# A change to a kernel

A Trainium2 kernel in raw Bass. Each change is traced through the code before it is run; then its result is given, and at the end why.

## The inputs

From the reference program:

~~~python
kernel_name = 'mk_prb_d1_jaxref_r4_b0a03f'
~~~

The reference program's inputs, by name, type and shape:

~~~text
L0_attn_x: float32 [1, 4096, 256]
L0_attn_Wq: float32 [256, 256]
L0_attn_Wk: float32 [256, 256]
L0_attn_Wv: float32 [256, 256]
L0_ffn_gate_w: float32 [8, 256]
L0_ffn_gate_b: float32 [8]
L0_ffn_w1: float32 [8, 256, 352]
L0_ffn_b1: float32 [8, 352]
L0_ffn_w3: float32 [8, 256, 352]
L0_ffn_b3: float32 [8, 352]
L0_ffn_w2: float32 [8, 352, 256]
L0_ffn_b2: float32 [8, 256]
L0_ffn_sw1: float32 [256, 352]
L0_ffn_sb1: float32 [352]
L0_ffn_sw3: float32 [256, 352]
L0_ffn_sb3: float32 [352]
L0_ffn_sw2: float32 [352, 256]
L0_ffn_sb2: float32 [256]
~~~

## The kernel

This version passes the check below. Parts that the changes do not touch are left out, as marked.

~~~python
import concourse.bass as bass
from concourse import mybir
from contextlib import ExitStack
T = 4096
D = 256
H = 16
HD = D // H
E = 8
NS = E + 1
F = 352
P = 128
EPS = 1e-5
NT = T // P
QC = 512
CH = 256
NCH = T // QC
TPC = QC // P
TPU = CH // P
DT = D // P
NJ = 2 * DT
NP_ = 2
SROW = 3 * HD
ROWS = SROW + NP_
SHIFT = 2 * HD
HALF = P // 2
ENERGY_SCALE = 1.0 / 16.0
BOUND_LIMIT = 40.0 * 16.0
SB = 3
NPB = 8
SETTLE = 10
QCH = 4
KB = 4
KTB = NT // KB
GS = 2 * NT
GH = 2 * GS
SWEEPS = 2 * H
VC = HD + 1
VW = 32
FT = [128, 128, 96]
VE = D + E
HEAD0_K = 8 * 16
HEAD_K = 4 * 16
HEAD_Q = 16 * 16
TOP = 2
ST = (TOP * T + E * (CH - 1)) // CH
SH = T // CH
UNITS = SH + ST
SA = 8
SZ = SA + ST
FIRST_VALUES = 12
FIRST_GROUPS = 2 * FIRST_VALUES + 3
UNIT_VALUES = 18
UNIT_GROUPS = 2 * UNIT_VALUES
TANH_AT = 39
JOINS = 5
SCATTERS = 3
LATE_LOADS = {0: 2, 1: 3, 3: 4, 6: 5, 11: 6, 16: 7}
BL = 32
NB_ = QC // BL
ROW_LOADS = 4
W13 = 2 * DT * F
W2C = 3 * D
GB = 3
GATHER_FROM = FIRST_GROUPS + SZ * UNIT_GROUPS + 24
GATHER_STEP = 3
X_LOADS = (0, 4, 8, 16, 24, NT)
WARM = 20
FIRST = NCH // 2
XRING = 4
PAIRS = NT // 2
SIDE_PAIR = 5
LATE_PAIR = 10
INNER = PAIRS - 2
LN_GROUPS = ((0, 4), (4, 8), (8, 12), (12, 16), (16, 24), (24, NT))
LN_LOAD = (0, 1, 2, 2, 3, 4)
def shared(u):
    return u < SA or SZ <= u < UNITS
def routed(u):
    return SA <= u < SZ
def width(u):
    return min(CH, BL * (SZ - u)) if routed(u) else CH
def part_of_tokens(u):
    return u if u < SA else u - ST
def unit_start(u):
    return FIRST_GROUPS + u * UNIT_GROUPS
def shared_loads(u):
    return sum(1 for v in range(u + 1) if shared(v) and v % 2 == u % 2)
def key_job(c):
    return 4 * c if c < FIRST else 4 * FIRST + DT * (c - FIRST)
def query_job(c):
    return 4 * c + DT if c < FIRST else 4 * FIRST + DT * c
def pair_bank(n):
    if n >= INNER:
        return 6
    if n < LATE_PAIR:
        return 0 if n < SIDE_PAIR else 4
    return 2 * ((n - LATE_PAIR) % 3)
def late_bank(m):
    return 2 + m % 3
def score_buffer(turn, g):
    return (turn * GH + g) % SB
def prob_slot(g):
    return g % NPB
def layer_program(nc, x, wqT, wkT, wvT, gT, gate_b, w1, w3, w2, b13, b2, ident, hones, prefix, ones, steps_c, out):
# ... lines 105 to 109 left out
    ALU = mybir.AluOpType
    ACT = mybir.ActivationFunctionType
    AX = mybir.AxisListType.X
    ds = bass.ds
    ctx = ExitStack()
    with ctx:
        def sb(name, shape, dt):
            return ctx.enter_context(nc.sbuf_tensor(name, shape, dt))
        def sem(name):
            return ctx.enter_context(nc.semaphore(name))
        qk_parts = nc.dram_tensor("qk_parts", (NP_, 2 * D, T), f32, kind="Internal").ap()
        qshift_parts = nc.dram_tensor("qshift_parts", (NP_, H, T), f32, kind="Internal").ap()
        xnT_rows = nc.dram_tensor("xnT_rows", (D, T), f32, kind="Internal").ap()
        slot_x = nc.dram_tensor("slot_x", (ST * CH, D), f32, kind="Internal").ap()
        slot_y = nc.dram_tensor("slot_y", (ST * CH, D), f32, kind="Internal").ap()
# ... lines 125 to 158 left out
        with ExitStack() as fallback:
            q_every = fallback.enter_context(nc.sbuf_tensor("q_every", [P, T], f32r))
            q_tile = fallback.enter_context(nc.sbuf_tensor("q_tile", [P, P], f32r))
        with ExitStack() as front:
            first_cols = front.enter_context(nc.sbuf_tensor("first_cols", [P, 3072], f32))
            wqk_lo = front.enter_context(nc.sbuf_tensor("wqk_lo", [P, 2, DT, D], f32r))
            wqk_hi = front.enter_context(nc.sbuf_tensor("wqk_hi", [P, 2, DT, D], f32r))
            wvg_lo = front.enter_context(nc.sbuf_tensor("wvg_lo", [P, DT, VE], f32r))
            wvg_hi = front.enter_context(nc.sbuf_tensor("wvg_hi", [P, DT, VE], f32r))
# ... lines 168 to 171 left out
        with ExitStack() as stage:
            x_parts = stage.enter_context(nc.sbuf_tensor("x_parts", [P, XRING * 2 * DT * QC], f32r))
            part_a = stage.enter_context(nc.sbuf_tensor("part_a", [P, 2 * NP_ * DT * QC], f32))
            x_full = stage.enter_context(nc.sbuf_tensor("x_full", [P, 2 * DT * QC], f32))
            part_q = stage.enter_context(nc.sbuf_tensor("part_q", [P, NP_ * DT * QC], f32))
# ... lines 177 to 195 left out
        sq = pflat[:, 2048:3072].bitcast(bf16).rearrange("p (w i n) -> p w i n", w=2, i=DT)
        wqk = part_q[:, 0:2 * DT * D].rearrange("p (w t n) -> p w t n", w=2, t=DT)
        wvg = part_q[:, 2 * DT * D:2 * DT * D + DT * VE].rearrange("p (t n) -> p t n", t=DT)
        qnorm = pflat[:, 6208:6208 + QC]
        spart = pflat[:, 6720:6720 + NP_ * QC].bitcast(f32r).rearrange("p (s n) -> p s n", s=NP_)
# ... lines 201 to 216 left out
        PS = ctx.enter_context(nc.psum_tensor("PS", [P, 8 * QC], f32))
        def bank(b, n=1):
            return PS[:, b * QC:(b + n) * QC]
# ... lines 220 to 233 left out
        s_sq = sem("s_sq")
        s_res = sem("s_res")
        s_kst = [sem("s_kst0"), sem("s_kst1")]
        s_qst = [sem("s_qst0"), sem("s_qst1")]
        s_qlate = [sem(f"s_qlate{i}") for i in range(NCH - FIRST)]
        s_wh = sem("s_wh")
        s_wl = sem("s_wl")
        s_vwh = sem("s_vwh")
        s_vwl = sem("s_vwl")
        s_xh = sem("s_xh")
        s_xl = sem("s_xl")
# ... lines 245 to 335 left out
        N_CONST = 4
        N_CONST2 = 6
        def stored(c):
            return (c // 2 + 1) * (16 * NP_)
        F_BANK = 6
        O_BANK = 7
        def f_half(w):
            return PS[:, F_BANK * QC + w * CH:F_BANK * QC + (w + 1) * CH]
        q_cols = qk_parts.rearrange("s p (w c i r n) -> s p w c i r n", w=2, c=QCH, i=2, r=2)
        shift_cols = qshift_parts.rearrange("s h (w c i r n) -> s h w c i r n", w=2, c=QCH, i=2, r=2)
        def load_q_rows(queue, h, sweep, landed):
            for r in range(2):
                for i in range(2):
                    dst = q_ring[r * HALF:r * HALF + ROWS, sweep, i * QC:(i + 1) * QC].bitcast(f32)
                    for s in range(2):
                        queue.dma_start(dst[s * HD:(s + 1) * HD], q_cols[s, ds(h * HD, HD), sweep, :, i, r, :]).then_inc(landed, 16)
                    queue.dma_start(dst[SHIFT + NP_:ROWS], q_cols[0, ds(h * HD, HD), sweep, :, i, r, :]).then_inc(landed, 16)
        def load_q_shift(queue, h, sweep, landed):
            for r in range(2):
                for i in range(2):
                    dst = q_ring[r * HALF + SHIFT:r * HALF + SHIFT + NP_, sweep, i * QC:(i + 1) * QC].bitcast(f32)
                    queue.dma_start(dst, shift_cols[:, ds(h, 1), sweep, :, i, r, :].rearrange("s h c n -> (s h) c n")).then_inc(landed, 16)
        def store_shift(queue, half):
            rows = slice(half * HALF, (half + 1) * HALF)
            cols = slice(half * T // 2, (half + 1) * T // 2)
            for s in range(NP_):
                queue.wait_ge(s_s1, NP_ * half + s + 1)
                queue.dma_start(qshift_parts[s, :, cols].rearrange("h (c t) -> c h t", c=FIRST), spart[rows, s, :].bitcast(f32)).then_inc(s_sst[half], 16)
        block = ctx.enter_context(nc.Block())
        @block.sync
        def _(sp):
            def load_x(i):
                lo, hi = X_LOADS[i], X_LOADS[i + 1]
                sp.dma_start(resid[:, lo:hi, :], x_v[:, lo:hi, :]).then_inc(s_x[i], 16)
            load_x(0)
            for w, src in enumerate((wqT, wkT)):
                sp.dma_start(wqk[:, w, :, :], src.rearrange("(t p) n -> p t n", p=P)).then_inc(s_const, 16)
            sp.dma_start(ident_sb[:, :], ident).then_inc(s_const, 16)
            load_x(1)
            sp.dma_start(hones_sb[:, :, :], hones).then_inc(s_const, 16)
            load_x(2)
            sp.dma_start(wvg[:, :, 0:D], wvT.rearrange("(t p) n -> p t n", p=P)).then_inc(s_const2, 16)
            sp.dma_start(wvg[:, :, D:VE], gT.rearrange("(t p) n -> p t n", p=P)).then_inc(s_const2, 16)
            load_x(3)
            load_x(4)
# ... lines 381 to 384 left out
            def load_k_chunk(n):
                for r in range(2):
                    dst = k_stack[r * HALF:r * HALF + ROWS, n * QC:(n + 1) * QC].bitcast(f32)
                    sp.dma_start(dst[0:SHIFT],
                                 qk_parts[0, D:D + HD, n * QC:(n + 1) * QC].unsqueeze(0).to_broadcast([2, HD, QC])).then_inc(s_k[n // 2], 16)
                    sp.dma_start(dst[SHIFT + NP_:ROWS], qk_parts[1, D:D + HD, n * QC:(n + 1) * QC]).then_inc(s_k[n // 2], 16)
            def load_k_rows(h, i):
                cols = slice(i * KTB * P, (i + 1) * KTB * P)
                for r in range(2):
                    dst = k_stack[r * HALF:r * HALF + ROWS, cols].bitcast(f32)
                    sp.dma_start(dst[0:SHIFT],
                                 qk_parts[0, ds(D + h * HD, HD), cols].unsqueeze(0).to_broadcast([2, HD, KTB * P])).then_inc(s_k[i], 16)
                    sp.dma_start(dst[SHIFT + NP_:ROWS], qk_parts[1, ds(D + h * HD, HD), cols]).then_inc(s_k[i], 16)
            x_rows = xnT_rows.rearrange("(t p) n -> p t n", p=P)
            def store_keys(c):
                for s, ready in enumerate((s_hi, s_res)):
                    sp.wait_ge(ready, key_job(c) + DT)
                    sp.dma_start(store_v[s][:, DT:2 * DT, c * QC:(c + 1) * QC], key_part[c % 2][:, s, :, :].bitcast(f32)).then_inc(s_kst[c % 2], 16)
            def store_queries(c):
                for s, ready in enumerate((s_hi, s_res)):
                    sp.wait_ge(ready, query_job(c) + DT)
                    landed = s_qst[c % 2] if c < FIRST else s_qlate[c - FIRST]
                    sp.dma_start(store_v[s][:, 0:DT, c * QC:(c + 1) * QC], query_part[c][:, s, :, :].bitcast(f32)).then_inc(landed, 16)
# ... lines 408 to 454 left out
            def expert_of(u):
                if shared(u):
                    return 0
                if u == SA:
                    sp.wait_ge(s_pos, 2)
                return sp.value_load(tile_slot[0:1, u - SA:u - SA + 1], min_val=1, max_val=E)
            def load_up(u):
                sp.wait_ge(s_w13, u)
                if u >= 2:
                    sp.wait_ge(s_prod, 3 * (u - 1))
                slot = expert_of(u)
                sp.dma_start(w13_raw[:, 0, :, :], w1[ds(slot, 1), :, :].rearrange("e (t p) n -> p (e t) n", p=P)).then_inc(s_w13r, 16)
                sp.dma_start(w13_raw[:, 1, :, :], w3[ds(slot, 1), :, :].rearrange("e (t p) n -> p (e t) n", p=P)).then_inc(s_w13r, 16)
                sp.dma_start(bias_sb[:, u % 2, :], b13[ds(slot, 1), :, :].rearrange("e p n -> (e p) n")).then_inc(s_b[u % 2], 16)
            def load_down(u):
                if u == 0:
                    sp.wait_ge(s_wz, 1)
                else:
                    sp.wait_ge(s_w2, u)
                slot = expert_of(u)
                sp.dma_start(w2_raw[:, 0:2, :], w2[ds(slot, 1), 0:2 * P, :].rearrange("e (t p) n -> p (e t) n", p=P)).then_inc(s_w2r, 16)
                sp.dma_start(w2_raw[0:FT[2], 2, :], w2[ds(slot, 1), 2 * P:F, :].rearrange("e p n -> (e p) n")).then_inc(s_w2r, 16)
                sp.dma_start(w2_raw[FT[2]:FT[2] + 1, 2, :], b2[ds(slot, 1), :]).then_inc(s_w2r, 16)
# ... lines 478 to 486 left out
            def next_queries(h, sweep):
                sp.wait_ge(s_scores, h * GH + (sweep + 1) * GS + sweep * SETTLE)
                load_q_rows(sp, h + 1, sweep, s_q[sweep])
                load_q_shift(sp, h + 1, sweep, s_q[sweep])
            def next_keys(h, i):
                sp.wait_ge(s_scores, h * GH + GS + 2 * KTB * (i + 1) + (SETTLE if i == KB - 1 else 0))
                load_k_rows(h + 1, i)
            def zero_rows(lo, hi):
                for i in range(lo, hi):
                    sp.wait_ge(s_scores, 10 + i)
                    sp.dma_start(slot_x[i * CH:(i + 1) * CH, :].rearrange("(p a) d -> p (a d)", p=P), zeros[:, :]).then_inc(s_zst, 16)
# ... lines 498 to 541 left out
        def _(pe):
# ... lines 543 to 549 left out
            def turn_first():
                for t in range(TPC):
                    pe.wait_ge(s_first, t + 1)
                    for dt in range(DT):
                        last = pe.transpose(bank(dt)[:, t * P:(t + 1) * P], xn[:, 0, t, dt * P:(dt + 1) * P], ident_sb[:, :])
                last.then_inc(s_tr, 1)
                turned[0] += 1
# ... lines 557 to 568 left out
            def first_project(w, i):
                for dt in range(DT):
                    pe.wait_ge(s_xt, dt + 1)
                    cols = xfull[:, 0, dt, :]
                    if w == 0:
                        cols = cols.rearrange("p (t j r) -> p j t r", t=TPC, j=QCH)
                    last = pe.matmul(bank(4 - 2 * w + i), wqk[:, w, dt, i * P:(i + 1) * P], cols, start=(dt == 0), stop=(dt == DT - 1))
                last.then_inc(s_qk, 1)
            def project(c, w, i, b):
                cols = slice(i * P, (i + 1) * P)
                def moving(buf, dt):
                    return buf[:, dt, :] if w else buf[:, dt, :].rearrange("p (t j r) -> p j t r", t=TPC, j=QCH)
                hi, lo = xh[c % XRING], xl[c % XRING]
                for dt in range(DT):
                    pe.wait_ge(s_xh, DT * c + dt + 1)
                    pe.matmul(bank(b), wqk_hi[:, w, dt, cols], moving(hi, dt), start=(dt == 0), stop=False)
                    pe.matmul(bank(b), wqk_lo[:, w, dt, cols], moving(hi, dt), start=False, stop=False)
                pe.wait_ge(s_xl, c + 1)
                for dt in range(DT):
                    last = pe.matmul(bank(b), wqk_hi[:, w, dt, cols], moving(lo, dt), start=False, stop=(dt == DT - 1))
                last.then_inc(s_qk, 1)
            def keys(c, i):
                if c == 1 and i == 0:
                    pe.wait_ge(s_wl, 1)
                pe.wait_ge(s_res, key_job(c - 1) + i + 1)
                project(c, 1, i, 2 + i)
            def queries(c, i):
                pe.wait_ge(s_res, query_job(c - 1) + i + 1)
                project(c, 0, i, 4 + i)
            def late_queries(c, i):
                m = (c - FIRST) * DT + i
                pe.wait_ge(s_res, key_job(NCH - 1) + m + 1 if m < DT else query_job(FIRST) + m - 2)
                if m == 2:
                    pe.wait_ge(s_vc, LATE_PAIR)
                project(c, 0, i, late_bank(m))
            def key_norms(c):
                pe.wait_ge(s_sq, key_job(c) + DT)
                own = slice(P - H - H * c, 2 * P - H - H * c)
                for dt in range(DT):
                    last = pe.matmul(bank(7), hones_b[:, dt, own], sq[:, 1, dt, :],
                                     start=(c == 0 and dt == 0), stop=(c == NCH - 1 and dt == DT - 1))
                last.then_inc(s_nk, 1)
            def query_norms(c):
                pe.wait_ge(s_sq, query_job(c) + DT)
                own = slice(P - H - H * c, 2 * P - H - H * c)
                for dt in range(DT):
                    last = pe.matmul(bank(6 if c < FIRST else 5), hones_b[:, dt, own], sq[:, 0, dt, :],
                                     start=(c % FIRST == 0 and dt == 0), stop=(c % FIRST == FIRST - 1 and dt == DT - 1))
                last.then_inc(s_nq, 1)
            def value_rows(n):
                if n == 0:
                    pe.wait_ge(s_vwl, 1)
                if n < SIDE_PAIR or n == LATE_PAIR:
                    pe.wait_ge(s_xt, DT * turned[0])
# ... lines 623 to 635 left out
                for i in range(2):
                    c, t = (2 * n + i) // TPC, (2 * n + i) % TPC
                    rows = slice(t * P, (t + 1) * P)
                    for dt in range(DT):
                        dst = bank(pair_bank(n) + i)[:, 0:VE]
                        pe.matmul(dst, xh[c % XRING][:, dt, rows], wvg_hi[:, dt, :], start=(dt == 0), stop=False)
                        pe.matmul(dst, xh[c % XRING][:, dt, rows], wvg_lo[:, dt, :], start=False, stop=False)
                        last = pe.matmul(dst, xl[c % XRING][:, dt, rows], wvg_hi[:, dt, :], start=False, stop=(dt == DT - 1))
                last.then_inc(s_v, 1)
                paired[0] = n + 1
# ... lines 646 to 751 left out
            def up(u, j, w):
                n = 0
                for dt in range(DT):
                    for a, b in ((w13_hi, x_hi), (w13_hi, x_lo), (w13_lo, x_hi)):
                        last = pe.matmul(f_half(w)[0:FT[j], 0:width(u)], a[u % 2][:, w, dt, j * P:j * P + FT[j]],
                                         b[:, dt * CH:dt * CH + width(u)], start=(n == 0), stop=(n == 3 * DT - 1))
                        n += 1
                return last
# ... lines 760 to 795 left out
            def next_scores(count):
                for n in range(issued[0], issued[0] + count):
                    if n < SB:
                        pe.wait_ge(s_vc, INNER)
                    if n >= SB:
                        pe.wait_ge(s_exp, n - SB + 1)
                        issued[2] = max(issued[2], n - SB + 1)
                    if n < H * GH:
                        scores(n // GH, n // GH, n % GH)
                issued[0] += count
            def next_values(count):
                for m in range(issued[1], issued[1] + count):
                    if issued[2] < 2 * m + 2:
                        pe.wait_ge(s_exp, 2 * m + 2)
                        issued[2] = 2 * m + 2
                    values(m // GS, m // NT % 2, m % NT)
                issued[1] += count
            def count_choices():
                pe.wait_ge(s_prod, 2)
                pe.wait_ge(s_mask, 1)
                cm = chosen[:, :, :].rearrange("p t e -> p (t e)")
                pe.matmul(bank(F_BANK)[:, 0:NT * E], prefix_sb[:, :], cm, start=True, stop=True)
                pe.matmul(bank(F_BANK)[:, NT * E:2 * NT * E], ones_sb[:, :], cm, start=True, stop=True).then_inc(s_pre, 1)
            def unit(u):
                next_scores(2)
                up_both(u, 0)
                next_scores(2)
                next_values(2)
                next_scores(3)
                up_both(u, 1)
                next_scores(2)
                next_values(2)
                next_scores(3)
                next_values(2)
                next_scores(3)
                next_values(2)
                next_scores(3)
                if u == 0:
                    count_choices()
                down_tile(u - 1, 0)
                down_tile(u - 1, 1)
                next_scores(3)
                next_values(2)
                next_scores(3)
                next_values(2)
                next_scores(3)
                up_both(u, 2)
                next_scores(2)
                next_values(2)
                next_scores(3)
                next_values(2)
                next_scores(3)
                next_values(2)
                next_scores(1)
            next_scores(SB)
            value_rows(INNER)
            next_scores(2)
            value_rows(INNER + 1)
            next_scores(2)
            pe.wait_ge(s_vin, 2)
            next_values(1)
            for n in range(2):
                next_scores(1)
                next_values(1)
            while issued[1] < FIRST_VALUES:
                next_scores(2)
                next_values(1)
            for u in range(UNITS):
                unit(u)
            for n in range(6):
                next_scores(2)
                next_values(1)
            down_tile(UNITS - 1, 0)
            down_tile(UNITS - 1, 1)
            while issued[1] < SWEEPS * NT:
                next_scores(2)
                next_values(1)
        @block.scalar
        def _(act):
            def root(g):
                lo, hi = LN_GROUPS[g]
                act.wait_ge(s_var, g + 1)
                nc.scalar.activation(ln_t[:, 1, lo:hi], ln_t[:, 0, lo:hi], ACT.Sqrt).then_inc(s_std, 1)
            def take_tokens(c):
                act.wait_ge(s_tr, c + 1)
                if c >= 2:
                    act.wait_ge(s_xd[c % 2], 16 * (c // 2))
                    act.wait_ge(s_xl, c - 1)
                for dt in range(DT):
                    nc.scalar.activation(xh[c % XRING][:, dt, :], bank(dt), ACT.Copy).then_inc(s_xh, 1)
                    nc.scalar.activation(xfull[:, c % 2, dt, :], bank(dt), ACT.Copy).then_inc(s_xt, 1)
            def take_first():
                act.wait_ge(s_tr, 1)
                for dt in range(DT):
                    nc.scalar.activation(xfull[:, 0, dt, :], bank(dt), ACT.Copy).then_inc(s_xt, 1)
                for dt in range(DT):
                    nc.scalar.activation(xh[0][:, dt, :], bank(dt), ACT.Copy).then_inc(s_xh, 1)
            def split_keys(c, i):
                if i == 0 and c >= 2:
                    act.wait_ge(s_kst[c % 2], stored(c - 2))
                if i == 0 and c:
                    act.wait_ge(s_nk, c)
                b = 2 + i
                act.wait_ge(s_qk, key_job(c) + i + 1)
                nc.scalar.activation(key_part[c % 2][:, 0, i, :], bank(b), ACT.Copy).then_inc(s_hi, 1)
                nc.scalar.activation(sq[:, 1, i, :], bank(b), ACT.Square).then_inc(s_sq, 1)
            def split_queries(c, i):
                if i == 0 and 2 <= c < 6:
                    act.wait_ge(s_qst[c % 2], stored(c - 2))
                if i == 0 and c == 6:
                    act.wait_ge(s_kst[1], stored(7))
                if i == 0 and c == 7:
                    act.wait_ge(s_kst[0], stored(6))
                if i == 0 and c:
                    act.wait_ge(s_nq, c)
                b = 4 + i if c < FIRST else late_bank((c - FIRST) * DT + i)
                act.wait_ge(s_qk, query_job(c) + i + 1)
                nc.scalar.activation(query_part[c][:, 0, i, :], bank(b), ACT.Copy).then_inc(s_hi, 1)
                nc.scalar.activation(sq[:, 0, i, :], bank(b), ACT.Square).then_inc(s_sq, 1)
            def keep_values(n):
                if n == 12:
                    act.wait_ge(s_qlate[0], 16 * NP_)
                act.wait_ge(s_v, n + 1)
                src = bank(pair_bank(n), 2).rearrange("p (i n) -> p i n", i=2)
                nc.scalar.activation(v_all[:, 2 * n:2 * n + 2, :], src[:, :, 0:VE], ACT.Copy).then_inc(s_vc, 1)
            root(0)
            take_first()
            root(1)
            act.wait_ge(s_const, 16 * N_CONST)
            nc.scalar.activation(wqk_hi[:, :, :, :], wqk, ACT.Copy).then_inc(s_wh, 1)
            split_keys(0, 0)
            split_keys(0, 1)
            take_tokens(1)
            split_queries(0, 0)
            split_queries(0, 1)
            root(2)
            act.wait_ge(s_const2, 16 * N_CONST2)
            nc.scalar.activation(wvg_hi[:, :, :], wvg, ACT.Copy).then_inc(s_vwh, 1)
            for c in range(1, FIRST):
                split_keys(c, 0)
                if c == 3:
                    root(4)
                split_keys(c, 1)
                if c > 1:
                    keep_values(2 * c - 3)
                split_queries(c, 0)
                take_tokens(c + 1)
                split_queries(c, 1)
                if c == 1:
                    root(3)
                keep_values(2 * c - 2)
            for c in range(FIRST, NCH):
                split_keys(c, 0)
                if c < NCH - 1:
                    take_tokens(c + 1)
                if c == FIRST:
                    keep_values(5)
                split_keys(c, 1)
                if c == FIRST:
                    root(5)
                    act.wait_ge(s_nq, FIRST)
                    nc.scalar.activation(qnorm[0:HALF, :], bank(6)[0:HALF, :], ACT.Sqrt).then_inc(s_qn, 1)
                keep_values(c + 2)
            split_queries(4, 0)
            split_queries(4, 1)
            split_queries(5, 0)
            split_queries(5, 1)
            act.wait_ge(s_kb, 1)
            nc.scalar.activation(kmax[:, 1:2], bank(7)[:, P:P + 1], ACT.Sqrt).then_inc(s_kroot, 1)
            split_queries(6, 0)
            split_queries(6, 1)
            split_queries(7, 0)
            split_queries(7, 1)
            keep_values(10)
            act.wait_ge(s_nq, NCH)
            nc.scalar.activation(qnorm[HALF:P, :], bank(5)[HALF:P, :], ACT.Sqrt).then_inc(s_qn, 1)
            nc.scalar.activation(rec[0:1, 0:1], ident_sb[0:1, 0:1], ACT.Exp)
            for n in range(11, INNER):
                keep_values(n)
            def tanh(u):
                act.wait_ge(s_prod, 3 * u + 3)
                if u:
                    act.wait_ge(s_hlo, u)
                nc.scalar.activation(hid[:, :, 0:width(u)], prod[u % 2][:, :, 0:width(u)], ACT.Tanh).then_inc(s_tanh, 1)
            for h in range(H):
                for g in range(GH):
                    if h == 0 and g == 5:
                        act.wait_ge(s_v, PAIRS)
                    if h == 0 and g == 6:
                        for half in range(2):
                            act.wait_ge(s_sst[half], 16 * NP_)
                    if h == 0 and g == 8:
                        act.wait_ge(s_lg_m, 1)
                        nc.scalar.activation(sc, bi, ACT.Exp).then_inc(s_lg_e, 1)
                    act.wait_ge(s_scores, h * GH + (g + 1))
                    nc.scalar.activation(probs[:, prob_slot(g), :], bank(2 * score_buffer(h, g), 2), ACT.Exp,
                                         scale=ENERGY_SCALE).then_inc(s_exp, 1)
                    u, place = divmod(h * GH + g - FIRST_GROUPS - TANH_AT, UNIT_GROUPS)
                    if place == 0 and 0 <= u < UNITS:
                        tanh(u)
            act.wait_ge(s_resid, SH + SWEEPS)
            for c in range(NCH - 2, NCH):
                nc.scalar.dma_start(out_v[:, c * TPC:(c + 1) * TPC, D - HD:D], resid[:, c * TPC:(c + 1) * TPC, D - HD:D]).then_inc(s_out, 16)
        @block.gpsimd
        def _(pool):
            nc.gpsimd.memset(hones_b[:, :, :], 0.0).then_inc(s_hb, 1)
            pool.wait_ge(s_xn, NCH - 1)
            nc.gpsimd.memset(v_head[:, :, :], 0.0).then_inc(s_ones, 1)
            pool.wait_ge(s_ones, 1)
            for r in range(2):
                nc.gpsimd.memset(k_stack[r * HALF + SHIFT:r * HALF + SHIFT + NP_, :].bitcast(f32), 1.0).then_inc(s_kone, 1)
                pool.wait_ge(s_kone, r + 1)
            nc.gpsimd.memset(v_head[:, :, HD:HD + 1], 1.0).then_inc(s_ones, 1)
            pool.wait_ge(s_ones, 2)
            for half in range(2):
                pool.wait_ge(s_qst[half], stored(FIRST - 2 + half))
            load_q_rows(nc.gpsimd, 0, 0, s_qfirst)
            store_shift(nc.gpsimd, 0)
            pool.wait_ge(s_sst[0], 16 * NP_)
            load_q_shift(nc.gpsimd, 0, 0, s_qfirst)
            pool.wait_ge(s_qlate[1], 16 * NP_)
            nc.gpsimd.memset(w2_raw[FT[2]:P, 2, :], 0.0).then_inc(s_wz, 1)
            pool.wait_ge(s_wz, 1)
            nc.gpsimd.memset(zeros[:, :], 0.0).then_inc(s_zero, 1)
            pool.wait_ge(s_zero, 1)
            def load_shared(u):
                if u >= 2:
                    pool.wait_ge(s_xboth, u - 1)
                nc.gpsimd.dma_start(slot_in[:, u % 2, :].rearrange("p (t n) -> p t n", t=DT),
                                    xnT_rows[:, part_of_tokens(u) * CH:(part_of_tokens(u) + 1) * CH].rearrange("(t p) n -> p t n", p=P)).then_inc(s_xin[u % 2], 16)
            def row_load(u):
                if u >= 2:
                    pool.wait_ge(s_scat[u % 2], 16 * TPU * TOP * (u // 2))
                rows = y_sb[:, u % 2, :].rearrange("p (t d) -> p t d", t=TPU)
                nc.gpsimd.dma_start(rows, x[0, u * CH:(u + 1) * CH, :].rearrange("(t p) d -> p t d", p=P)).then_inc(s_xs[u % 2], 16)
            def scatter(u):
                pool.wait_ge(s_scores, unit_start(1 + u // SCATTERS) + 4 + 10 * (u % SCATTERS))
                rows = y_sb[:, u % 2, :].rearrange("p (t d) -> p t d", t=TPU)
                pool.wait_ge(s_xs[u % 2], 16 * (u // 2 + 1))
                for t in range(TPU):
                    tile = u * TPU + t
                    last = nc.gpsimd.tensor_scalar(rows[:, t, :], rows[:, t, :], mv[:, tile, 0:1], rstd[:, tile:tile + 1],
                                                   ALU.subtract, ALU.mult)
                last.then_inc(s_xrow, 1)
                pool.wait_ge(s_xrow, u + 1)
                for t in range(TPU):
                    for k in range(TOP):
                        nc.gpsimd.indirect_dma_start(
                            out=slot_x, out_offset=bass.IndirectOffsetOnAxis(ap=pos[:, u * TPU + t, k:k + 1], axis=0),
                            in_=rows[:, t, :], in_offset=None).then_inc(s_scat[u % 2], 16)
                        if t == 0 and k == 0 and u + 1 < SH:
                            row_load(u + 1)
            def store_y(u):
                pool.wait_ge(s_yc, u + 1)
                nc.gpsimd.dma_start(slot_y[(u - SA) * CH:(u - SA + 1) * CH, :].rearrange("(t p) d -> p t d", p=P),
                                    y_sb[:, u % 2, :].rearrange("p (t d) -> p t d", t=TPU)).then_inc(s_yst[u % 2], 16)
            for half in range(2):
                pool.wait_ge(s_xd[half], 16 * FIRST)
            load_shared(0)
            load_shared(1)
            for u in range(SZ + 1):
                if u + 2 < SA or u + 2 in (SZ, SZ + 1):
                    load_shared(u + 2)
                if u == 0:
                    pool.wait_ge(s_pos, 1)
                    row_load(0)
                    pool.wait_ge(s_zst, 16 * ST)
                for v in range(SCATTERS * u, min(SCATTERS * (u + 1), SH)):
                    scatter(v)
                if routed(u - 1):
                    store_y(u - 1)
            pool.wait_ge(s_yst[0], 16 * ((ST + 1) // 2))
            pool.wait_ge(s_yst[1], 16 * (ST // 2))
            for c in range(NT):
                b = c % GB
                if c in LATE_LOADS:
                    load_shared(SZ + LATE_LOADS[c])
                if c >= GB:
                    pool.wait_ge(s_used, c - GB + 1)
                for k in range(TOP):
                    pool.wait_ge(s_scores, GATHER_FROM + GATHER_STEP * (TOP * c + k))
                    nc.gpsimd.indirect_dma_start(
                        out=got[b][:, k, :], out_offset=None, in_=slot_y,
                        in_offset=bass.IndirectOffsetOnAxis(ap=pos[:, c, k:k + 1], axis=0)).then_inc(s_got[b], 16)
        @block.vector
        def _(dve):
            steps = [0]
            def link(ins):
                steps[0] += 1
                ins.then_inc(s_dve, 1)
                dve.wait_ge(s_dve, steps[0])
            V = nc.vector
            V.memset(o_t[:, :, :], 0.0).then_inc(s_warm, 1)
            def variances(g):
                lo, hi = LN_GROUPS[g]
                dve.wait_ge(s_x[LN_LOAD[g]], 16)
                for t in range(lo, hi):
                    last = V.bn_stats(stats[:, t, :], resid[:, t, :])
                link(last)
                for t in range(lo, hi):
                    last = V.bn_aggr(mv[:, t, :], stats[:, t, :])
                link(last)
                V.tensor_scalar(ln_t[:, 0, lo:hi], mv[:, lo:hi, 1], EPS, None, ALU.add).then_inc(s_var, 1)
            def deviations(g):
                lo, hi = LN_GROUPS[g]
                dve.wait_ge(s_var, g + 1)
                dve.wait_ge(s_std, g + 1)
                link(V.reciprocal(rstd[:, lo:hi], ln_t[:, 1, lo:hi]))
                link(V.tensor_tensor(ln_t[:, 2, lo:hi], rstd[:, lo:hi], rstd[:, lo:hi], ALU.mult))
                link(V.tensor_tensor(ln_t[:, 2, lo:hi], ln_t[:, 2, lo:hi], ln_t[:, 0, lo:hi], ALU.mult))
                link(V.tensor_scalar(ln_t[:, 2, lo:hi], ln_t[:, 2, lo:hi], -0.5, 1.5, ALU.mult, ALU.add))
                link(V.tensor_tensor(rstd[:, lo:hi], rstd[:, lo:hi], ln_t[:, 2, lo:hi], ALU.mult))
            def normalise(c):
                if c >= 2:
                    dve.wait_ge(s_tr, c - 1)
                for t in range(TPC):
                    tile = c * TPC + t
                    last = V.tensor_scalar(xn[:, c % 2, t, :], resid[:, tile, :], mv[:, tile, 0:1], rstd[:, tile:tile + 1],
                                           ALU.subtract, ALU.mult)
                    if c == 0:
                        last.then_inc(s_first, 1)
                if c:
                    last.then_inc(s_xn, 1)
            def tokens_low(c):
                for dt in range(DT):
                    dve.wait_ge(s_xt, DT * c + dt + 1)
                    dve.wait_ge(s_xh, DT * c + dt + 1)
                    last = V.tensor_tensor(xl[c % XRING][:, dt, :], xfull[:, c % 2, dt, :], xh[c % XRING][:, dt, :].bitcast(f32), ALU.subtract)
                last.then_inc(s_xl, 1)
            def key_rest(c, i):
                dve.wait_ge(s_sq, key_job(c) + i + 1)
                buf = key_part[c % 2]
                V.tensor_tensor(buf[:, 1, i, :], bank(2 + i), buf[:, 0, i, :].bitcast(f32), ALU.subtract).then_inc(s_res, 1)
            def query_rest(c, i):
                dve.wait_ge(s_sq, query_job(c) + i + 1)
                buf = query_part[c]
                b = 4 + i if c < FIRST else late_bank((c - FIRST) * DT + i)
                V.tensor_tensor(buf[:, 1, i, :], bank(b), buf[:, 0, i, :].bitcast(f32), ALU.subtract).then_inc(s_res, 1)
            variances(0)
            deviations(0)
            normalise(0)
            dve.wait_ge(s_const, 16 * N_CONST)
            dve.wait_ge(s_hb, 1)
            V.tensor_copy(hones_b[:, :, P - H:P], hones_sb[:, :, :]).then_inc(s_hb, 1)
            variances(1)
            deviations(1)
            normalise(1)
            key_rest(0, 0)
            dve.wait_ge(s_wh, 1)
            V.tensor_tensor(wqk_lo[:, :, :, :], wqk, wqk_hi[:, :, :, :].bitcast(f32), ALU.subtract).then_inc(s_wl, 1)
            tokens_low(0)
            key_rest(0, 1)
            tokens_low(1)
            query_rest(0, 0)
            query_rest(0, 1)
            variances(2)
            deviations(2)
            normalise(2)
            dve.wait_ge(s_vwh, 1)
            V.tensor_tensor(wvg_lo[:, :, :], wvg, wvg_hi[:, :, :].bitcast(f32), ALU.subtract).then_inc(s_vwl, 1)
            for c in range(1, FIRST):
                key_rest(c, 0)
                if c == 3:
                    deviations(4)
                    normalise(4)
                key_rest(c, 1)
                if c == 1:
                    variances(3)
                query_rest(c, 0)
                tokens_low(c + 1)
                query_rest(c, 1)
                if c == 1:
                    deviations(3)
                    normalise(3)
                if c == 2:
                    variances(4)
                if c == 3:
                    normalise(5)
                    variances(5)
            for c in range(FIRST, NCH):
                key_rest(c, 0)
                if c < NCH - 1:
                    tokens_low(c + 1)
                key_rest(c, 1)
                if c == FIRST:
                    deviations(5)
                if c < NCH - 2:
                    normalise(c + 2)
            dve.wait_ge(s_nk, NCH)
            V.reduce_max(kmax[:, 0:1], bank(7), axis=AX).then_inc(s_mk, 1)
            query_rest(4, 0)
            dve.wait_ge(s_kt, 1)
            link(V.reduce_max(krow[0:1, P:P + H], bank(7)[0:1, 0:P].rearrange("p (c h) -> p h c", h=H), axis=AX))
            V.tensor_copy(krow[0:1, 0:P].rearrange("p (c h) -> p c h", h=H),
                          krow[0:1, P:P + H].unsqueeze(1).to_broadcast([1, NCH, H])).then_inc(s_krow, 1)
            query_rest(4, 1)
            query_rest(5, 0)
            query_rest(5, 1)
            dve.wait_ge(s_kroot, 1)
            link(V.tensor_scalar(kmax[:, 2:3], kmax[:, 1:2], -1.0, None, ALU.mult))
            def shift_rows(half):
                rows = slice(half * HALF, (half + 1) * HALF)
                dve.wait_ge(s_qn, half + 1)
                V.tensor_scalar(spart[rows, 0, :], qnorm[rows, :], kmax[rows, 2:3], None, ALU.mult).then_inc(s_s1, 1)
                dve.wait_ge(s_s1, NP_ * half + 1)
                V.scalar_tensor_tensor(spart[rows, 1, :], qnorm[rows, :], kmax[rows, 2:3], spart[rows, 0, :].bitcast(f32),
                                       ALU.mult, ALU.subtract).then_inc(s_s1, 1)
            shift_rows(0)
            query_rest(6, 0)
            query_rest(6, 1)
            query_rest(7, 0)
            query_rest(7, 1)
            dve.wait_ge(s_qn, 2)
            link(V.reduce_max(qbound[:, 0:1], qnorm, axis=AX))
            V.tensor_tensor(qbound[:, 1:2], qbound[:, 0:1], kmax[:, 1:2], ALU.mult).then_inc(s_gcol, 1)
            dve.wait_ge(s_grow, 1)
            link(V.reduce_max(flag_f[0:1, 0:1], bank(6)[0:1, 0:P], axis=AX))
            link(V.tensor_scalar(flag_f[0:1, 1:2], flag_f[0:1, 0:1], BOUND_LIMIT, None, ALU.is_le))
            link(V.tensor_scalar(flag_f[0:1, 2:3], flag_f[0:1, 1:2], -1.0, 1.0, ALU.mult, ALU.add))
            V.tensor_copy(flag_i[0:1, 0:1], flag_f[0:1, 2:3]).then_inc(s_flag, 1)
            shift_rows(1)
            dve.wait_ge(s_flag, 1)
            flag = dve.value_load(flag_i[0:1, 0:1], min_val=0, max_val=1)
            with dve.If(flag):
                dve.wait_ge(s_tr, NCH)
                dve.wait_ge(s_nk, NCH)
                dve.wait_ge(s_kst[1], stored(NCH - 1))
                for c in range(FIRST, NCH):
                    dve.wait_ge(s_qlate[c - FIRST], 16 * NP_)
                V.memset(q_every[SHIFT:SHIFT + NP_, :].bitcast(f32), 0.0).then_inc(s_qzero, 1)
                with dve.Fori(0, H) as h:
                    with dve.Fori(0, NT) as t:
                        dve.wait_ge(s_qzero, 1)
                        dve.wait_ge(s_gload, h * 64 + 64)
                        V.tensor_copy(q_tile[0:ROWS, :], q_every[0:ROWS, ds(t * P, P)].bitcast(f32)).then_inc(s_gq, 1)
                        for half in range(2):
                            dve.wait_ge(s_gs, h * (2 * NT) + t * 2 + (half + 1))
                            V.reduce_max(gmax[:, half:half + 1], bank(4 * half, 4), axis=AX).then_inc(s_gr, 1)
                        dve.wait_ge(s_gr, h * (2 * NT) + t * 2 + 2)
                        V.tensor_scalar(nmax[:, ds(t, 1), ds(h, 1)].rearrange("p a b -> p (a b)"), gmax[:, 0:1],
                                        gmax[:, 1:2], -1.0, ALU.max, ALU.mult).then_inc(s_loop, 1)
                        dve.wait_ge(s_loop, h * NT + t + 1)
                for half in range(2):
                    dve.wait_ge(s_sst[half], 16 * NP_)
                dve.wait_ge(s_gt, 1)
                for n in range(NCH):
                    if n:
                        dve.wait_ge(s_gst, 16 * n)
                    V.tensor_copy(spart[0:H, 0, :], PS[0:H, n * QC:(n + 1) * QC]).then_inc(s_gc, 1)
                    dve.wait_ge(s_gc, n + 1)
                    V.tensor_tensor(spart[0:H, 1, :], PS[0:H, n * QC:(n + 1) * QC], spart[0:H, 0, :].bitcast(f32), ALU.subtract).then_inc(s_shift, 1)
            def copy_v(h, i):
                tiles = slice(i * KTB, (i + 1) * KTB)
                V.tensor_copy(v_head[:, tiles, 0:HD], v_all[:, tiles, ds(h * HD, HD)]).then_inc(s_vh, 1)
            dve.wait_ge(s_ones, 2)
            def keep_inner(n):
                dve.wait_ge(s_v, n + 1)
                src = bank(pair_bank(n), 2).rearrange("p (i n) -> p i n", i=2)
                V.tensor_copy(v_all[:, 2 * n:2 * n + 2, :], src[:, :, 0:VE]).then_inc(s_vin, 1)
            for i in range(KB - 1):
                dve.wait_ge(s_vc, (i + 1) * (KTB // 2))
                copy_v(0, i)
            dve.wait_ge(s_qlate[0], 16 * NP_)
            keep_inner(INNER)
            keep_inner(INNER + 1)
            dve.wait_ge(s_vc, INNER)
            dve.wait_ge(s_vin, 2)
            copy_v(0, KB - 1)
            def bc(ap):
                return ap.unsqueeze(2).to_broadcast([P, NT, E])
            def over_tokens(ap):
                return ap.unsqueeze(1).to_broadcast([P, NT, E])
            lg = v_all[:, :, D:VE]
            down = over_tokens(steps_sb[:, 0:E])
            dve.wait_ge(s_kst[1], stored(NCH - 1))
            for c in (6, 7):
                dve.wait_ge(s_qlate[c - FIRST], 16 * NP_)
            for half in range(2):
                dve.wait_ge(s_xd[half], 16 * FIRST)
            link(V.reduce_max(rs[:, 0, :], lg, axis=AX))
            V.tensor_tensor(bi, lg, bc(rs[:, 0, :]), ALU.subtract).then_inc(s_lg_m, 1)
            dve.wait_ge(s_lg_e, 1)
            link(V.reduce_sum(rs[:, 0, :], sc, axis=AX))
            link(V.reciprocal(rs[:, 1, :], rs[:, 0, :]))
            link(V.tensor_tensor(sc, sc, bc(rs[:, 1, :]), ALU.mult))
            link(V.tensor_tensor(bi, sc, over_tokens(gb_sb[:, :]), ALU.add))
            for k, oh in enumerate((oh1, oh2)):
                link(V.reduce_max(rs[:, 0, :], bi, axis=AX))
                link(V.tensor_tensor(t1, bi, bc(rs[:, 0, :]), ALU.is_equal))
                link(V.tensor_tensor(t1, t1, down, ALU.mult))
                link(V.reduce_max(rs[:, 1, :], t1, axis=AX))
                link(V.tensor_tensor(oh, down, bc(rs[:, 1, :]), ALU.is_equal))
                if k == 0:
                    link(V.scalar_tensor_tensor(bi, oh, -3.0e38, bi, ALU.mult, ALU.add))
            V.tensor_tensor(chosen[:, :, :], oh1, oh2, ALU.add).then_inc(s_mask, 1)
            for k, oh in enumerate((oh1, oh2)):
                link(V.tensor_tensor(t1, sc, oh, ALU.mult))
                link(V.reduce_sum(weight[:, :, k], t1, axis=AX))
            def places():
                cnt, full, end, over, start, key, rank, rest, jump = (sizes[:, i, :] for i in range(9))
                for e in range(E):
                    last = V.tensor_tensor_scan(cum[:, :, e], ones_sb[:, 0:NT], ranks[:, 1, :, e], 0.0, ALU.mult, ALU.add)
                link(last)
                link(V.tensor_copy(cnt, cum[:, NT - 1, :]))
                def tiles_above(lo, dst):
                    link(V.tensor_scalar(over, cnt, -float(lo), None, ALU.add))
                    link(V.tensor_tensor(cmp_sz[:, :, :], over.unsqueeze(2).to_broadcast([P, E, E]),
                                         steps_sb[:, E:2 * E].unsqueeze(1).to_broadcast([P, E, E]), ALU.is_gt))
                    link(V.reduce_sum(dst, cmp_sz[:, :, :], axis=AX))
                tiles_above(CH - 0.5, full)
                tiles_above(E * CH + CH - 0.5, end)
                link(V.tensor_tensor(full, full, end, ALU.add))
                link(V.tensor_tensor_scan(end, ones_sb[:, 0:E], full, 0.0, ALU.mult, ALU.add))
                link(V.tensor_tensor(start, end, full, ALU.subtract))
                link(V.tensor_scalar(rest, full, float(CH), None, ALU.mult))
                link(V.tensor_tensor(key, cnt, rest, ALU.subtract))
                link(V.scalar_tensor_tensor(key, key, 2.0 * E, steps_sb[:, 0:E], ALU.mult, ALU.add))
                link(V.tensor_tensor(cmp_sz[:, :, :], key.unsqueeze(1).to_broadcast([P, E, E]),
                                     key.unsqueeze(2).to_broadcast([P, E, E]), ALU.is_gt))
                link(V.reduce_sum(rank, cmp_sz[:, :, :], axis=AX))
                link(V.tensor_scalar(rank, rank, end[:, E - 1:E], None, ALU.add))
                link(V.tensor_tensor(jump, rank, end, ALU.subtract))
                link(V.tensor_scalar(jump, jump, float(CH), None, ALU.mult))
                link(V.tensor_scalar(start, start, float(CH), None, ALU.mult))
                link(V.tensor_tensor(at, cum, ranks[:, 1, :, :], ALU.subtract))
                link(V.tensor_tensor(at, at, ranks[:, 0, :, :], ALU.add))
                link(V.tensor_tensor(t1, at, over_tokens(rest), ALU.is_ge))
# ... lines 1323 to 1340 left out
            def resid_written(ins):
                changed[0] += 1
                ins.then_inc(s_resid, 1)
            def take_output(n):
                dve.wait_ge(s_pv, n + 1)
                V.transpose(o_t[:, :, :].rearrange("p b d -> p (b d)"), bank(O_BANK)).then_inc(s_osb, 1)
# ... lines 1347 to 1358 left out
            def next_v(h, i):
                if i < KB - 1:
                    dve.wait_ge(s_pvb, h * (KB - 1) + (i + 1))
                else:
                    dve.wait_ge(s_pv, h * 2 + 2)
                copy_v(h + 1, i)
            def gate(u, j):
                if j == 0:
                    dve.wait_ge(s_b[u % 2], (u // 2) * 16 + 16)
                dve.wait_ge(s_ab, 3 * u + j + 1)
                V.tensor_scalar(gate_in[0:FT[j], 0:width(u)], f_half(0)[0:FT[j], 0:width(u)], bias_sb[0:FT[j], u % 2, j:j + 1], 0.5,
                                ALU.add, ALU.mult).then_inc(s_gin, 1)
            def product(u, j):
                dve.wait_ge(s_gin, 3 * u + j + 1)
                V.scalar_tensor_tensor(prod[u % 2][0:FT[j], j, 0:width(u)], f_half(1)[0:FT[j], 0:width(u)], bias_sb[0:FT[j], u % 2, 3 + j:4 + j],
                                       gate_in[0:FT[j], 0:width(u)], ALU.add, ALU.mult).then_inc(s_prod, 1)
            def hidden(u):
                dve.wait_ge(s_tanh, u + 1)
                V.scalar_tensor_tensor(hid[:, :, 0:width(u)], hid[:, :, 0:width(u)], 1.0, prod[u % 2][:, :, 0:width(u)], ALU.add, ALU.mult).then_inc(s_hid, 1)
            def hidden_hi(u):
                dve.wait_ge(s_hid, u + 1)
                own = slice(0, width(u))
                V.tensor_copy(hid_hi[:, 0:2, own], hid[:, 0:2, own])
                V.tensor_copy(hid_hi[0:FT[2], 2, own], hid[0:FT[2], 2, own]).then_inc(s_hhi, 1)
            def hidden_lo(u):
                dve.wait_ge(s_hhi, u + 1)
                own = slice(0, width(u))
                V.tensor_tensor(hid_lo[:, 0:2, own], hid[:, 0:2, own], hid_hi[:, 0:2, own].bitcast(f32), ALU.subtract)
                V.tensor_tensor(hid_lo[0:FT[2], 2, own], hid[0:FT[2], 2, own], hid_hi[0:FT[2], 2, own].bitcast(f32),
                                ALU.subtract).then_inc(s_hlo, 1)
            def up_hi(u):
                dve.wait_ge(s_w13r, 32 * (u + 1))
                V.tensor_copy(w13_hi[u % 2][:, :, :, :], w13_raw[:, :, :, :]).then_inc(s_w13h, 1)
            def up_lo(u):
                dve.wait_ge(s_w13h, u + 1)
                V.tensor_tensor(w13_lo[u % 2][:, :, :, :], w13_raw[:, :, :, :], w13_hi[u % 2][:, :, :, :].bitcast(f32), ALU.subtract).then_inc(s_w13, 1)
            def down_hi(u):
                dve.wait_ge(s_w2r, 48 * (u + 1))
                V.tensor_copy(w2_hi[:, :, :], w2_raw[:, :, :]).then_inc(s_w2h, 1)
            def down_lo(u):
                dve.wait_ge(s_w2h, u + 1)
                V.tensor_tensor(w2_lo[:, :, :], w2_raw[:, :, :], w2_hi[:, :, :].bitcast(f32), ALU.subtract).then_inc(s_w2, 1)
            def turn_tokens(u):
                dve.wait_ge(s_slots[u % 2], 16 * ROW_LOADS * ((u - SA) // 2 + 1))
                V.transpose(x_t[:, :], slot_in[:, u % 2, :]).then_inc(s_tt, 1)
            def tokens_hi(u):
                if shared(u):
                    dve.wait_ge(s_xin[u % 2], 16 * shared_loads(u))
                else:
                    dve.wait_ge(s_tt, u - SA + 1)
                dve.wait_ge(s_ab, 3 * u)
                V.tensor_copy(x_hi[:, :], slot_in[:, u % 2, :] if shared(u) else x_t[:, :]).then_inc(s_xhi, 1)
            def tokens_lo(u):
                dve.wait_ge(s_xhi, u + 1)
                V.tensor_tensor(x_lo[:, :], slot_in[:, u % 2, :] if shared(u) else x_t[:, :], x_hi[:, :].bitcast(f32),
                                ALU.subtract).then_inc(s_xboth, 1)
            def keep(u):
                dve.wait_ge(s_y, u + 1)
# ... lines 1417 to 1449 left out
            def join(u, count):
                for n in range(count if u >= SZ + 2 else 0):
                    if joined[0] < NT:
                        combine()
# ... lines 1454 to 1516 left out
def kernel(**inputs):
# ... lines 1518 to 1522 left out
    def columns(shared, routed):
        b = np.concatenate([shared[None], routed], 0)
        full = np.zeros((NS, 3 * P), b.dtype)
        full[:, :F] = b
        return full.reshape(NS, 3, P).transpose(0, 2, 1)
    def slots(shared, routed):
        return np.concatenate([shared[None], routed], 0)
# ... lines 1530 to 1544 left out
    aps = [nc.dram_tensor("in_" + n, v.shape, mb.dt.from_np(v.dtype), kind="ExternalInput").ap() for n, v in arrays.items()]
    out = nc.dram_tensor("out_0", (1, T, D), mb.dt.float32, kind="ExternalOutput").ap()
# ... lines 1547 to 1550 left out
~~~

## The check

Each version is built for the chip and then run in the instruction-level simulator with its race detector on. The run must end, and the outputs must be finite and agree with the reference within bounds. A version can fail by a data race, a semaphore race, a deadlock, NaN or inf, wrong values, a read of memory that it has not written, or a refusal by the build. The simulator fills memory that was never written with NaN and refuses most reads of bytes that still belong to an earlier tile.

## Change 1, to the kernel above

~~~diff
--- before.py
+++ after.py
@@ -933,16 +933,14 @@
             nc.scalar.activation(wvg_hi[:, :, :], wvg, ACT.Copy).then_inc(s_vwh, 1)
             for c in range(1, FIRST):
                 split_keys(c, 0)
-                if c == 3:
-                    root(4)
                 split_keys(c, 1)
                 if c > 1:
                     keep_values(2 * c - 3)
                 split_queries(c, 0)
                 take_tokens(c + 1)
                 split_queries(c, 1)
-                if c == 1:
-                    root(3)
+                if c < FIRST:
+                    root(c + 2)
                 keep_values(2 * c - 2)
             for c in range(FIRST, NCH):
                 split_keys(c, 0)
@@ -952,7 +950,6 @@
                     keep_values(5)
                 split_keys(c, 1)
                 if c == FIRST:
-                    root(5)
                     act.wait_ge(s_nq, FIRST)
                     nc.scalar.activation(qnorm[0:HALF, :], bank(6)[0:HALF, :], ACT.Sqrt).then_inc(s_qn, 1)
                 keep_values(c + 2)
@@ -999,6 +996,10 @@
         @block.gpsimd
         def _(pool):
             nc.gpsimd.memset(hones_b[:, :, :], 0.0).then_inc(s_hb, 1)
+            pool.wait_ge(s_wh, 1)
+            nc.gpsimd.tensor_tensor(wqk_lo[:, :, :, :], wqk, wqk_hi[:, :, :, :].bitcast(f32), ALU.subtract).then_inc(s_wl, 1)
+            pool.wait_ge(s_vwh, 1)
+            nc.gpsimd.tensor_tensor(wvg_lo[:, :, :], wvg, wvg_hi[:, :, :].bitcast(f32), ALU.subtract).then_inc(s_vwl, 1)
             pool.wait_ge(s_xn, NCH - 1)
             nc.gpsimd.memset(v_head[:, :, :], 0.0).then_inc(s_ones, 1)
             pool.wait_ge(s_ones, 1)
@@ -1141,26 +1142,25 @@
             deviations(1)
             normalise(1)
             key_rest(0, 0)
-            dve.wait_ge(s_wh, 1)
-            V.tensor_tensor(wqk_lo[:, :, :, :], wqk, wqk_hi[:, :, :, :].bitcast(f32), ALU.subtract).then_inc(s_wl, 1)
             tokens_low(0)
             key_rest(0, 1)
             tokens_low(1)
             query_rest(0, 0)
+            variances(2)
             query_rest(0, 1)
-            variances(2)
             deviations(2)
             normalise(2)
-            dve.wait_ge(s_vwh, 1)
-            V.tensor_tensor(wvg_lo[:, :, :], wvg, wvg_hi[:, :, :].bitcast(f32), ALU.subtract).then_inc(s_vwl, 1)
             for c in range(1, FIRST):
                 key_rest(c, 0)
-                if c == 3:
-                    deviations(4)
-                    normalise(4)
                 key_rest(c, 1)
                 if c == 1:
                     variances(3)
+                if c == 2:
+                    variances(4)
+                if c == 3:
+                    normalise(5)
+                if c == 1:
+                    dve.wait_ge(s_vwl, 1)
                 query_rest(c, 0)
                 tokens_low(c + 1)
                 query_rest(c, 1)
@@ -1168,17 +1168,16 @@
                     deviations(3)
                     normalise(3)
                 if c == 2:
-                    variances(4)
+                    deviations(4)
+                    normalise(4)
+                    variances(5)
                 if c == 3:
-                    normalise(5)
-                    variances(5)
+                    deviations(5)
             for c in range(FIRST, NCH):
                 key_rest(c, 0)
                 if c < NCH - 1:
                     tokens_low(c + 1)
                 key_rest(c, 1)
-                if c == FIRST:
-                    deviations(5)
                 if c < NCH - 2:
                     normalise(c + 2)
             dve.wait_ge(s_nk, NCH)
~~~

### Trace

1. Hunks in order.
 - ACT loop `range(1, FIRST)`: `root(4)` (in c=3) and `root(3)` (in c=1) become `root(c + 2)` after `split_queries(c, 1)`. Touches ln_t, s_var, s_std.
 - ACT loop `range(FIRST, NCH)`: `root(5)` is removed before the qnorm Sqrt.
 - Pool: after the hones_b memset come two `tensor_tensor` subtracts, into wqk_lo and wvg_lo, with waits on s_wh and s_vwh and increments of s_wl and s_vwl.
 - DVE prologue: the two subtracts and their waits leave, and `variances(2)` moves before `query_rest(0, 1)`.
 - DVE loop: `variances(4)` moves to mid c=2, `normalise(5)` to mid c=3, `deviations(4)`, `normalise(4)` and `variances(5)` to the end of c=2, and `deviations(5)` to the end of c=3. A wait on s_vwl joins c=1.

2. ACT roots. FIRST is NCH // 2 = 4, so c runs over 1, 2, 3 and `if c < FIRST` always holds. The calls are root(3), root(4), root(5), after root(0), root(1) and root(2). Each is called once and in order, so s_std still ends at 6 and `dve.wait_ge(s_std, g + 1)` keeps its meaning. LN_GROUPS has six entries, so index 5 is in range.

3. Can ACT and DVE block each other over s_var and s_std? Trips by hand:
 - Prologue: root(2) needs s_var 3. DVE reaches `variances(2)` after `query_rest(0, 0)`, which needs only s_sq 3 from split_queries(0, 0), earlier on ACT. `deviations(2)` then needs s_std 3, given by root(2) after split_queries(0, 1).
 - c=1: root(3) needs s_var 4. `variances(3)` follows key_rest(1, 1), whose Square is earlier on ACT. `deviations(3)` closes the DVE trip and waits for root(3), which closes the ACT trip before `keep_values(0)`.
 - c=2: `variances(4)` gives s_var 5 after key_rest(2, 1). root(4) follows split_queries(2, 1), and `deviations(4)` follows query_rest(2, 1). `variances(5)` then gives s_var 6, needing only the x load.
 - c=3: root(5) needs s_var 6, already issued at the DVE end of c=2. `deviations(5)` at the end of c=3 waits for s_std 6.
 Every edge points to an earlier place on the other queue, so these waits form no cycle.

4. Are normalise inputs ready? Group 4 is tiles 16 to 23. `normalise(4)` reads tiles 16–19 and `normalise(5)` tiles 20–23; both follow `deviations(4)`, whose writes end in `link`, which waits for completion. `normalise(6)` and `normalise(7)` use tiles 24–31, group 5, and run in c=4 and c=5 after `deviations(5)`. The mv values come from linked `bn_aggr`. The ln_t slices of different groups are disjoint, so keeping `variances(5)` open across trip 3 overwrites nothing.

5. Does an earlier normalise overwrite xn still being transposed, or stall? `normalise(4)` writes xn half 0 after `dve.wait_ge(s_tr, 3)`, the transposes of chunks 0, 1 and 2. `normalise(5)` writes half 1 after s_tr 4, which includes chunk 3. turn_xn is left out, but ACT's `take_tokens(3)` in trip 2 waits `s_tr, 4`, and it stands before split_queries(2, 1), which feeds query_rest(2, 1). DVE has therefore passed s_tr 4 before trip 3. The s_xn increments stay in order 1 to 7, so Pool's `wait_ge(s_xn, NCH - 1)` means the same.

6. Pool operands. wqk_lo is [P, 2, 2, 256] and wvg_lo is [P, 2, 264], both in SBUF; wqk and wvg are part_q views, also in SBUF, starting at partition 0 like the outputs. No PSUM is touched, which the Trainium skill's GPSIMD reference forbids that engine; it lists an elementwise TENSOR_TENSOR there, on fp32 arithmetic. Output dtype f32r, with f32 inputs through `.bitcast(f32)`, is the form DVE used. The Trainium skill does not say how Pool writes f32r, so that remains a small doubt. The dense free dimensions do not change from the DVE form.

7. Are the Pool inputs written and visible? ACT waits `s_const, 16 * N_CONST` before `wqk_hi` and increments s_wh at its completion; Pool waits s_wh 1. Thus both the wqk loads and wqk_hi precede the read. `s_const2, 16 * N_CONST2` before wvg_hi gives the same through s_vwh. The second Pool subtract reads nothing the first one wrote and writes nothing the first one touched, so the lack of ordering between Q7 cores is harmless. Consumers: `keys(1, 0)` waits s_wl 1 and `value_rows(0)` waits s_vwl 1. Each semaphore still receives one increment, from one instruction.

8. Does anything overwrite part_q while Pool still reads it? The query_part aliases are left out; the new `if c == 1: dve.wait_ge(s_vwl, 1)` points to query_part[1]. That buffer's [s, i, n] layout puts part 0 in columns 0–1023, over wqk, and part 1 in 1024–2047, over wvg (1024–1551).
 - Part 1 is written by `query_rest(1, i)` on DVE. DVE formerly did the wvg read itself; now the s_vwl wait stands just before `query_rest(1, 0)`.
 - Part 0 is written by ACT in split_queries(1, i) after s_qk reaches 7. The PE job order puts `keys(1, 0)`, job 4, before `queries(1, 0)`, job 6, and keys(1, 0) waits `s_wl, 1`. Pool's wqk read is finished by then. ACT's own wvg read precedes this in its queue.
 The alias to query_part[0] is excluded by the printed flow: split_queries(0, 0) runs before ACT copies wvg, and query_rest(0) would destroy wvg.

9. Could the new waits close a cycle? Pool's memset of hones_b still precedes them, so DVE's `s_hb, 1` is met. s_wh and s_vwh come from ACT before its c loop. ACT reaches wvg_hi after root(2), needing DVE only up to `variances(2)`, before the s_vwl wait. Pool's later duties all follow `s_xn, 7`, reached by DVE in c=5. No cycle appears.

10. Removed DVE wait on s_wh: does a later DVE write rely on it? `tokens_low(0)` waits s_xt and s_xh itself, and key_rest and query_rest wait s_sq. Later reuse of wqk_lo and wvg_lo memory must follow PE's reads, and those follow s_wl and s_vwl. Rounding: one fp32 subtraction replaces the same subtraction, so the values should agree with the earlier ones.

11. Weighing. No certain or schedule-dependent fault was found. The riskiest new access is Pool's read of wvg in part_q beside `query_rest(1, 0)`, closed by `dve.wait_ge(s_vwl, 1)`; wqk is closed by `pe.wait_ge(s_wl, 1)` in `keys`. Residual doubt lies in the hidden aliases and in f32r output on Pool. The forecast is that the version passes.

Verdict before the run: it passes the check (chance of passing: 85 in 100).

### Result

The version passed the check. It also gave the right result on a Trainium2 chip.

## Why change 1 passed

A near version failed with a data race:

~~~text
RaceCondition: Single-core race (core 0)
WRITE(part_q) without proper synchronization with prior op READ(part_q) which is Pool instruction #8, but this WRITE is only synchronized with Pool instructions through #7.
Prior Instruction I-22591 :  PL TensorTensor wait:S[s_vwh]>=1 out=[dt.float32r@wvg_lo_set:[[528, 128], [1, 528]]] in=[dt.float32@part_q_set+1024:[[2048, 128], [1, 528]], dt.float32@wvg_hi_set:[[528, 128], [1, 528]]] op=AluOpType.subtract  update:S[s_vwl]++1
[cut]
~~~

From that version to this one:

~~~diff
--- before.py
+++ after.py
@@ -1160,4 +1160,6 @@
                 if c == 3:
                     normalise(5)
+                if c == 1:
+                    dve.wait_ge(s_vwl, 1)
                 query_rest(c, 0)
                 tokens_low(c + 1)
~~~

Change 1 moves the wvg_lo subtraction from DVE to Pool. Its operand `wvg` is columns 1024 to 1551 of `part_q`, staging memory that is reused soon afterwards. In the kernel before, DVE performed the read itself, with `wvg_lo` ahead of the c loop, and the `link` waits in `variances(3)` ordered the later DVE writes `query_rest(1, i)` after it. The move ends that order. `query_rest` waits only for `s_sq`, and that chain reaches Pool's subtractions only through `s_wl`, by way of `pe.wait_ge(s_wl, 1)` in `keys`: the wqk subtraction, not the one after it.

The line `dve.wait_ge(s_vwl, 1)` in trip c=1, just before `query_rest(1, 0)`, restores the order. The near version lacks only that wait. Its message names the wvg read at `part_q_set+1024`, Pool instruction #8, and a write to `part_q` synchronized with Pool only through #7. The writer is not named; likely it is `query_rest(1, 0)`, since the wait stands directly before it and the definition of `query_part` is left out.

The wqk half is covered by `s_wl` before ACT writes. The rule, that a write must be synchronized with another engine's prior read, comes from the message; a skill page adds that engines synchronize only through semaphores.

The trace in hindsight. The forecast was right. Step 8 decided it: it located wvg at columns 1024 to 1551 of part_q, named `query_rest(1, i)` as the next writer, and closed it with the s_vwl wait. The near version's message bears out that place.

Step 8 rested on the left-out `query_part` aliases, inferred from the new wait; step 5 left turn_xn aside and closed through the printed `take_tokens(3)`. The result settles the doubt in step 6: Pool's f32r output was accepted by the build and gave the right result on the chip.

To carry over. When a subtraction that reads reused staging memory moves to another engine, check each later writer of those bytes for a wait that covers that very read, directly or through other engines; a wait on an earlier instruction of the new engine, here `s_wl`, does not cover the next one.
